# A change to a kernel

A Trainium2 kernel in raw Bass for eight cores. Each change is traced through the code before it is run; then its result is given, and at the end why.

## The inputs

From the reference program:

~~~python
kernel_name = 'mk_prb_d2_jaxref_r8_cfa3c7'
~~~

The reference program's inputs, by name, type and shape, before any split over the cores:

~~~text
L0_attn_hidden_states: float32 [16, 256, 128]
L0_attn_qkv_w: float32 [384, 128]
L0_attn_q_norm_w: float32 [128]
L0_attn_k_norm_w: float32 [128]
L0_attn_lr_proj_w: float32 [12, 128]
L0_attn_lr_proj_b: float32 [12]
L0_attn_w0: float32 [4, 64, 32]
L0_attn_w1: float32 [4, 32, 64]
L0_attn_w2: float32 [4, 64, 32]
L0_ffn_wqkv: float32 [2, 128, 1536]
L0_ffn_q_scale: float32 [2, 64]
L0_ffn_k_scale: float32 [2, 64]
L0_ffn_wo: float32 [2, 512, 128]
L0_ffn_ln_g: float32 [2, 128]
L0_ffn_ln_b: float32 [2, 128]
L0_ffn_w1: float32 [2, 128, 682]
L0_ffn_b1: float32 [2, 682]
L0_ffn_w2: float32 [2, 341, 128]
L0_ffn_b2: float32 [2, 128]
L1_attn_Wq: float32 [128, 128]
L1_attn_bq: float32 [128]
L1_attn_Wk: float32 [128, 128]
L1_attn_bk: float32 [128]
L1_attn_Wv: float32 [128, 128]
L1_attn_bv: float32 [128]
L1_attn_Wo: float32 [128, 128]
L1_attn_bo: float32 [128]
L1_ffn_gate_w: float32 [8, 128]
L1_ffn_w1: float32 [8, 512, 128]
L1_ffn_b1: float32 [8, 512]
L1_ffn_w2: float32 [8, 128, 512]
L1_ffn_b2: float32 [8, 128]
~~~

## The kernel

This version passes the check below. Parts that the changes do not touch are left out, as marked.

~~~python
import math
from contextlib import ExitStack
import concourse.bass as bass
from concourse import mybir
F32 = mybir.dt.float32
F32R = mybir.dt.float32r
BF16 = mybir.dt.bfloat16
U32 = mybir.dt.uint32
ALU = mybir.AluOpType
ACT = mybir.ActivationFunctionType
AX_X = mybir.AxisListType.X
P = 128
CORES = 8
B, S, D = 16, 256, 128
SLOTS = B // CORES
TILES = S // P
NT = SLOTS * TILES
NH, DH, DHID = 4, 32, 64
DEPTH, HEADS, DIM_HEAD, WINDOW = 2, 8, 64, 64
INNER = HEADS * DIM_HEAD
HID = int(D * 4 * 2 / 3)
HALF = HID + HID % 2
CH = [(c * P, min(P, HID - c * P)) for c in range((HID + P - 1) // P)]
EXPERTS, HIDDEN = 8, 512
EC = HIDDEN // P
COMP, TOP_K = 4, 64
SC = S // COMP
ROUNDS = TOP_K // 8
BIG = 3.0e38
LN_EXP = "natural_log_exp_and_others"
LN_SCALE = 2.0 ** 16
TABLE_COLS = dict(rot_cos=TILES * 2 * DIM_HEAD, rot_sin=TILES * 2 * DIM_HEAD, qk_scale=DEPTH * 2 * DIM_HEAD,
                  band=TILES * P)
FW_COLS = dict(fw_q=P, q_norm=P, fw_gate=P, fw_up=P, fw_down=2 * 2 * DH)
NCH = len(CH)
SMALL_COLS = dict(b1a=DEPTH * NCH, b1g=DEPTH * NCH, b2=DEPTH, ln_g=DEPTH, ln_b=DEPTH, a_bq=1, a_bk=1,
                  m_b1=EXPERTS * EC, iota8=EXPERTS, m_gate=EXPERTS, causal=P, a_bv=P, a_bo=P,
                  a_wq=P, a_wk=P, a_wv=P, a_wo=P)
def layer_beats(l):
    return [(name, l, t) for name, t in (
        ("qk", 0), ("norm", 0), ("qk", 1), ("unit", 0), ("norm", 1), ("rot", 0), ("v", 0), ("unit", 1),
        ("v", 1), ("rot", 1), ("turn", 0), ("sim", 0), ("turn", 1), ("exp", 0),  ("sim", 1),
        ("exp", 1), ("turn_p", 0), ("pv", 0), ("turn_p", 1), ("mean", 0), ("pv", 1), ("turn_o", 0), ("mean", 1), ("turn_o", 1),
        ("wo", 0), ("ln", 0),
        ("ln_out", 0), ("gate", 0), ("product", 0), ("down", 0))]
MAIN = ([("start", 0, 0), ("turn_x", 0, 0)] + [beat for l in range(DEPTH) for beat in layer_beats(l)]
        + [("x1", 0, 0), ("y", 0, 0), ("project", 0, 0), ("compress", 0, 0)])
ATTENTION = ([("scores", 0, t) for t in range(TILES)] + [("top", 0, r) for r in range(ROUNDS)]
             + [(name, t, 0) for t in range(TILES) for name in ("sparse", "soft", "mix", "turn_w")]
             + [("attend", 0, 0), ("attend_out", 0, 0)])
MIXTURE = ([("route", 0, 0), ("up", 0, 0), ("combine", 0, 0), ("up", 0, 1), ("turn_comb", 0, 0), ("up", 1, 0),
            ("expert_bias", 0, 0), ("out", 0, 0), ("add", 0, 0)]
           + [beat for e in range(1, EXPERTS) for beat in
              [("up", e, 1)] + [("up", e + 1, 0)] * (e + 1 < EXPERTS) + [("out", e, 0), ("add", e, 0)]])
FAST_WEIGHTS = [("fw_q", 0, 0), ("fw_norm", 0, 0), ("fw_turn", 0, 0), ("fw_up", 0, 0), ("fw_act", 0, 0), ("fw_down", 0, 0)]
SPLITS = ([("split_w1", l, h) for l in range(DEPTH) for h in range(2)] + [("split_qkv", DEPTH - 1, k) for k in range(3)]
          + [("split_up", e, 0) for e in range(EXPERTS)])
STRANDS = {"a": (0, MAIN), "b": (1, MAIN), "f": (1, FAST_WEIGHTS), "p": (0, ATTENTION), "q": (1, ATTENTION),
           "m": (0, MIXTURE), "n": (1, MIXTURE), "w": (0, SPLITS)}
TURNS = {
    "PE": "aaabbfaaaaaaaaaafffaaffbaabbbbbbaaaaaaaaaabbabbababaabbaaabbaaaabbaabbbbbbbaabababbaabbbaabbbbaabbaaaaaabbababbbabbaaabbabbabbbbpbpmmmmmbmmbmmmbbbmmmmbmbmqqmmmnnnnmmmnnnmnnnnmmmnnnmnnnnnmmmnnnnmnqqqqqqqqqqqqnnppppppppppppmmmnnnnnqqqqppppnpqpnnqmnabmnwwwwwwwwwwwwwww",
    "DVE": "aabbaaffaaaafaaaafffaaaaabbaaaaabbaaabbbbaaaabbbbaaabbbaaaabbbbbabbbaaabbbbaabbaabaaabbbbbaaaaaaaabbbbbaaaabbbbbaaaaabbbbbbbbaammmbbbbppppmmmmpbbmmbbbmmmmppbbnnnmmmmqqqqqmmmmqnnnnppnnpqnnnnqmmmmqqnnnnnnnnqqqpppmmmmnnnnppppqqqqnnnnnnnnmmmmpppqqqmmmnnnwwwwwwwwwwwwwww",
    "Activation": "aaabbfaafaaaaaafaafaabaaaabbaaaaaaabbbbabbabbaabbaababbbaabbaaaabbbbbaabbaabbaabbabaaabbaabbaaaaabbbbabbaabbbabbbaaabbaabbbbbmbppbmmmmbbmmmmmbbbmbmmmmbnqqmmmmnnnnmmmmnnnnnnmmmnnnnppppppppppmnnnnqqqqqqqqqqnnnnmmmmqqqqppppnnnnnnnppmmmqqpqnnnnabffpqmmnnwwwwwwwwwwwwwww",
    "Pool": "aaaaaaaaaaaawwwwwwwwwwbbbbbbbbaaaaaaaaaaaaaaaaabbbbaaaaaaaaaaaaabbbbbbbbbbbbbbbbbwwbbbbbbbbbbbbbaaaaaaaaaaaaaaaaawwwaaaaabbbbbbbbbbbbbbbbbbbbbbpppppppppppqppppqqqqqqqqqqqqqqaabbffffffpppppqqqqqmmmmmmmmmmmmmmmmmmmmmmmmmmmmmmmmmmmmnnnnnnnnnnnnnnnnnnnnnnnnnnnnnnnnnnnn",
}
def beats(turns):
    rest = {strand: iter(todo) for strand, (_, todo) in STRANDS.items()}
    order = [(STRANDS[strand][0], *next(rest[strand])) for strand in turns]
    assert len(order) == sum(len(todo) for _, todo in STRANDS.values())
    return order
def build(nc, x_d, out_d, w):
    ctx = ExitStack()
    with ctx:
        def sb(name, shape, dt=F32):
            return ctx.enter_context(nc.sbuf_tensor(name, shape, dt))
        def sem(name):
            return ctx.enter_context(nc.semaphore(name))
        def parts(packed, cols):
            out, at = {}, 0
            for name, n in cols.items():
                out[name] = packed[:, at:at + n]
                at += n
            return out
# ... lines 84 to 88 left out
        bandb = sb("bandb", [P, TILES, P], BF16)
        tab_cos = sb("tab_cos", [P, DEPTH, TILES, 2, DIM_HEAD])
        tab_sin = sb("tab_sin", [P, DEPTH, TILES, 2, DIM_HEAD])
        third = sb("third", [P, 3])
        wqkv0 = sb("wqkv0", [P, 3 * INNER])
        wqkv1_hi, wqkv1_lo = (sb(n, [P, 3 * INNER], F32R) for n in ("wqkv1_hi", "wqkv1_lo"))
        wo = sb("wo", [P, DEPTH, INNER // P, P])
        w1_hi, w1_lo = (sb(n, [P, DEPTH, 2 * HALF], F32R) for n in ("w1_hi", "w1_lo"))
        w2 = sb("w2", [P, DEPTH, NCH, P])
        a_bqs = sb("a_bqs", [P, 1])
        m_w1_hi, m_w1_lo = (sb(n, [P, EXPERTS, HIDDEN], F32R) for n in ("m_w1_hi", "m_w1_lo"))
# ... lines 100 to 103 left out
        rot_sin = table["rot_sin"].rearrange("p (t a n) -> p t a n", t=TILES, a=2)
        qk_scale = table["qk_scale"].rearrange("p (l n) -> p l n", l=DEPTH)
        qk_scale_halves = table["qk_scale"].rearrange("p (l a n) -> p l a n", l=DEPTH, a=2)
        fwc = parts(fast, FW_COLS)
        fw_q, q_norm, fw_gate, fw_up = fwc["fw_q"], fwc["q_norm"], fwc["fw_gate"], fwc["fw_up"]
        fw_down = fwc["fw_down"].rearrange("p (a n) -> p a n", a=2)
        col = parts(small, SMALL_COLS)
        b1a = col["b1a"].rearrange("p (l c) -> p l c", l=DEPTH)
        b1g = col["b1g"].rearrange("p (l c) -> p l c", l=DEPTH)
        m_b1 = col["m_b1"].rearrange("p (e c) -> p e c", e=EXPERTS)
        b2, ln_g, ln_b, a_bq, a_bk = col["b2"], col["ln_g"], col["ln_b"], col["a_bq"], col["a_bk"]
        iota8, m_gate, causal, a_bv, a_bo = col["iota8"], col["m_gate"], col["causal"], col["a_bv"], col["a_bo"]
        a_wq, a_wk, a_wv, a_wo = col["a_wq"], col["a_wk"], col["a_wv"], col["a_wo"]
        x0 = sb("x0", [P, NT, P])
        stats = sb("stats", [P, NT, 6])
        meanvar = sb("meanvar", [P, NT, 2])
        rstd = sb("rstd", [P, NT])
        vareps = sb("vareps", [P, NT])
        newt = sb("newt", [P, NT, 16])
        ln_root = sb("ln_root", [P, 1])
        fw_n = sb("fw_n", [P, NT + NT * NH])
        fw_r = sb("fw_r", [P, NT + NT * NH])
        fw_t = sb("fw_t", [P, NT + NT * NH])
        qk_n = sb("qk_n", [P, NT, 16])
        xn = sb("xn", [P, NT, P])
        xT = sb("xT", [P, SLOTS, S])
        hT = sb("hT", [P, SLOTS, S + 1])
        AT = 2
        x_hi = sb("x_hi", [P, SLOTS, S + AT], F32R)
        x_lo = sb("x_lo", [P, SLOTS, S + AT], F32R)
        res = sb("res", [P, NT, P])
        ms0 = sb("ms0", [P, NT])
        hs0 = sb("hs0", [P, NT, NH])
        hr0 = sb("hr0", [P, NT, NH])
        bufA = sb("bufA", [P, NT, 16, DIM_HEAD])
        bufB = sb("bufB", [P, NT, 16, DIM_HEAD])
# ... lines 140 to 148 left out
        oT = oT.rearrange("p s (k n) -> p s k n", k=4)
        x1, yn = (tables[:, k * NT * P:(k + 1) * NT * P].rearrange("p (n d) -> p n d", n=NT) for k in range(2))
        y_out = fast[:, 0:NT * P].rearrange("p (n d) -> p n d", n=NT)
        yT = sb("yT", [P, SLOTS, S])
# ... lines 153 to 166 left out
        def by_tile(n):
            nonlocal at
            at += TILES * n
            both = inB[:, :, at - TILES * n:at].rearrange("p s (t n) -> p s t n", t=TILES)
            return [both[:, j // TILES, j % TILES] for j in range(NT)]
        raw, wrk, csc = by_tile(S + SC), by_tile(S), by_tile(S)
        at = 0
        def by_sequence(n):
            nonlocal at
            at += n
            return inC[:, :, at - n:at]
# ... lines 178 to 184 left out
        th = inB[:, 1, 0:2 * NT * P].rearrange("p (s a n) -> p s a n", s=SLOTS, a=2)
        w1 = inC[:, 1, 0:DEPTH * 2 * HALF].rearrange("p (l n) -> p l n", l=DEPTH)
        wqkv1 = qkT[:, 1].rearrange("p c n -> p (c n)")[:, 0:3 * INNER]
        m_w1 = m_w2[:].rearrange("p e c n -> p e (c n)")
        ps = [ctx.enter_context(nc.psum_tensor(f"ps{s}", [P, 4, 512], F32)) for s in range(SLOTS)]
        psf = ps[1]
        EXPERT_OUT, MISC = 2, 3
# ... lines 192 to 207 left out
        hi_ready lo_ready h2_ready
        var_ready rstd_ready sc_done raw_ready top_ready cm_ready cmax_ready sp_ready ex_ready pw_ready
        pwT_done pwT_ready h_done relu_done eo_done acc_done""".split()
        gs = {n: [sem(f"{n}{s}") for s in range(SLOTS)] for n in names}
        weights_split = sem("weights_split")
        SPLIT_X = [("hn", 0), ("h", 1), ("hn", 1), ("y", 0)]
        MLP_PRODUCTS = ("x1T", "h2_tokens", "hnT", "gates", "hidden", "x2T")
        MLP_SUMS = ("h2", "hn", "gated", "x2")
        def unit(l, t):
            return TILES * l + t + 1
        def product(l, what):
            return len(MLP_PRODUCTS) * l + MLP_PRODUCTS.index(what) + 1
        def summed(l, what):
            return len(MLP_SUMS) * l + MLP_SUMS.index(what) + 1
        def split(what, l):
            return SPLIT_X.index((what, l)) + 1
        slots, tiles = range(SLOTS), range(TILES)
        def stream(s):
            return ps[s][:, 0, S:2 * S]
        def tok(t):
            return slice(t * P, (t + 1) * P)
        block = ctx.enter_context(nc.Block())
        @block.sync
        def _(sp):
            def load(name, dst, src):
                sp.dma_start(dst, src).then_inc(loaded[name], 16)
            xv = x_d.rearrange("b (t p) d -> b p t d", p=P)
            ov = out_d.rearrange("b (t p) d -> b p t d", p=P)
            sp.dma_start(x0[:, 0:TILES], xv[0]).then_inc(x_loaded[0], 16)
            load("wqk0", wqkv0[:, 0:2 * INNER], w["wqkv"][0][:, 0:2 * INNER])
            sp.dma_start(x0[:, TILES:2 * TILES], xv[1]).then_inc(x_loaded[1], 16)
            load("fast", fast[:], w["fast"])
            load("wv0", wqkv0[:, 2 * INNER:], w["wqkv"][0][:, 2 * INNER:])
            load("small", small[:], w["small"])
            load("wo", wo[:], w["wo"].rearrange("l (j p) n -> p l j n", p=P))
            load("w1", w1, w["w1"])
            for c, (o, n) in enumerate(CH):
                load("w2", w2[0:n, :, c, :], w["w2"][:, o:o + n, :].rearrange("l p n -> p l n"))
            load("wqkv1", wqkv1, w["wqkv"][1])
            load("m_w1", m_w1, w["m_w1"])
            load("m_b2", m_b2[:], w["m_b2"])
            def mix_values(l, s):
                if l > 0:
                    sp.wait_ge(gs["o_done"][s], unit(l - 1, 1))
                for t in tiles:
                    sp.wait_ge(gs["v_ready"][s], unit(l, t))
                    r = slice(64 * (1 - t), 64 * (2 - t))
                    sp.dma_start(vmix[r, s], v[r, s, t]).then_inc(loaded[f"vmix{s}"], 16)
            for s in slots:
                mix_values(0, s)
            mix_values(1, 0)
            sp.wait_ge(weights_split, len(SPLITS))
            load("m_w2", m_w2[:], w["m_w2"])
            mix_values(1, 1)
            for s in slots:
                sp.wait_ge(g["out_ready"], s + 1)
                sp.dma_start(ov[s], y_out[:, TILES * s:TILES * (s + 1)]).then_inc(stored, 16)
            sp.wait_ge(stored, 16 * SLOTS)
        @block.gpsimd
        def _(pool):
            n_link = 0
            def link(ins):
                nonlocal n_link
                n_link += 1
                ins.then_inc(pool_link, 1)
                pool.wait_ge(pool_link, n_link)
            pool.wait_ge(loaded["ident"], 16)
            nc.gpsimd.tensor_copy(identb[:], ident[:]).then_inc(identb_ready, 1)
            pool.wait_ge(loaded["tables"], 16)
            for l in range(DEPTH):
                nc.gpsimd.tensor_tensor(tab_cos[:, l].rearrange("p t a n -> p t (a n)"), rot_cos,
                                        qk_scale[:, l].unsqueeze(1).to_broadcast([P, TILES, 2 * DIM_HEAD]), ALU.mult)
                for h in range(2):
                    here, there = slice(32 * h, 32 * h + 32), slice(32 * (1 - h), 32 * (2 - h))
                    last = nc.gpsimd.tensor_tensor(tab_sin[:, l, :, :, here], rot_sin[:, :, :, here],
                                                   qk_scale_halves[:, l, :, there].unsqueeze(1).to_broadcast([P, TILES, 2, 32]), ALU.mult)
                last.then_inc(tab_ready, 1)
                if l == 0:
                    nc.gpsimd.tensor_copy(bandb[:].rearrange("p t n -> p (t n)"), table["band"]).then_inc(band_ready, 1)
            pool.wait_ge(loaded["small"], 16)
            nc.gpsimd.tensor_scalar(a_bqs[:], a_bq, float(D) ** -0.5, None, ALU.mult).then_inc(a_bqs_ready, 1)
            def sin_part(l, s, t, part):
                j, hs = TILES * s + t, slice(HEADS * part, HEADS * (part + 1))
                tab = tab_sin[:, l, t, part].rearrange("p (a n) -> p a n", a=2).unsqueeze(1).to_broadcast([P, HEADS, 2, DIM_HEAD // 2])
                halves = bufB[:, j, hs].rearrange("p h (a n) -> p h a n", a=2)
                return nc.gpsimd.tensor_tensor(bufA[:, j, hs].rearrange("p h (a n) -> p h a n", a=2), halves[:, :, ::-1], tab, ALU.mult)
            def split_weight(hi, lo, weight):
                nc.gpsimd.tensor_tensor(lo, weight, hi.bitcast(F32), ALU.subtract).then_inc(weights_split, 1)
            nc.gpsimd.dma_start(w1_hi[:], w["w1"]).then_inc(loaded["w1_hi"], 16)
            nc.gpsimd.dma_start(wqkv1_hi[:], w["wqkv"][1]).then_inc(loaded["wqkv1_hi"], 16)
            nc.gpsimd.dma_start(m_w1_hi[:], w["m_w1"]).then_inc(loaded["m_w1_hi"], 16)
            def beat(s, name, a, t):
                j = TILES * s + t
                if name == "split_qkv":
                    pool.wait_ge(loaded["wqkv1"], 16)
                    pool.wait_ge(loaded["wqkv1_hi"], 16)
                    n = slice(INNER * t, INNER * (t + 1))
                    split_weight(wqkv1_hi[:, n], wqkv1_lo[:, n], wqkv1[:, n])
                if name == "split_w1":
                    pool.wait_ge(loaded["w1"], 16)
                    pool.wait_ge(loaded["w1_hi"], 16)
                    n = slice(HALF * t, HALF * (t + 1))
                    split_weight(w1_hi[:, a, n], w1_lo[:, a, n], w1[:, a, n])
                if name == "split_up":
                    pool.wait_ge(loaded["m_w1"], 16)
                    pool.wait_ge(loaded["m_w1_hi"], 16)
                    split_weight(m_w1_hi[:, a], m_w1_lo[:, a], m_w1[:, a])
                if name == "ln_out":
                    pool.wait_ge(gs["hnT_ready"][s], a + 1)
                    nc.gpsimd.tensor_tensor(x_lo[:, s, AT:], hnT[:, s], x_hi[:, s, AT:].bitcast(F32), ALU.subtract
                                            ).then_inc(gs["lo_ready"][s], 1)
                if name == "y":
                    pool.wait_ge(g["yT_ready"], s + 1)
                    link(nc.gpsimd.tensor_copy(x_hi[:, s, AT:], yT[:, s]))
                    nc.gpsimd.tensor_tensor(x_lo[:, s, AT:], yT[:, s], x_hi[:, s, AT:].bitcast(F32), ALU.subtract
                                            ).then_inc(gs["lo_ready"][s], 1)
                if name == "norm" and t == 0:
                    pool.wait_ge(tab_ready, a + 1)
                    pool.wait_ge(gs["qc_ready"][s], a + 1)
                    pool.wait_ge(gs["qkn_ready"][s], unit(a, t))
                    sin_part(a, s, t, 0)
                if name == "rot":
                    pool.wait_ge(gs["qn_ready"][s], unit(a, t))
                    if t == 1:
                        sin_part(a, s, t, 0)
                    sin_part(a, s, t, 1).then_inc(gs["r_ready"][s], 1)
                if name == "scores":
                    pool.wait_ge(gs["raw_ready"][s], t + 1)
                    pool.nop(nofuse=True)
                    if t == 1:
                        nc.gpsimd.tensor_copy(csc[j][:, 0:P], raw[j][:, 0:P])
                    nc.gpsimd.tensor_tensor(csc[j][:, tok(t)], raw[j][:, tok(t)], causal, ALU.add).then_inc(gs["cm_ready"][s], 1)
                if name == "sparse":
                    j = TILES * s + a
                    pool.wait_ge(gs["top_ready"][s], a + 1)
                    link(nc.gpsimd.tensor_tensor(wrk[j], wrk[j], raw[j][:, 0:S], ALU.subtract))
                    pool.nop(nofuse=True)
                    link(nc.gpsimd.tensor_scalar(wrk[j], wrk[j], 0.0, None, ALU.is_lt))
                    nc.gpsimd.tensor_tensor(wrk[j], wrk[j], raw[j][:, 0:S], ALU.mult).then_inc(gs["sp_ready"][s], 1)
            for step in beats(TURNS["Pool"]):
                beat(*step)
        @block.scalar
        def _(act):
            act.dma_start(ident[:], w["ident"]).then_inc(loaded["ident"], 16)
            act.dma_start(tables[:], w["tables"]).then_inc(loaded["tables"], 16)
            nc.scalar.preload_act_table_set(LN_EXP)
            act.wait_ge(memsets_done, 1)
            n_link = 0
            def rsqrt(out, x, scale, bias, ready):
                nonlocal n_link
                n_link += 1
                nc.scalar.activation(out, x, ACT.Ln, scale=scale).then_inc(act_link, 1)
                act.wait_ge(act_link, n_link)
                nc.scalar.activation(out, out, ACT.Exp, scale=-0.5, bias=bias).then_inc(ready, 1)
            def ln_root_of(s, k):
                act.wait_ge(gs["var_ready"][s], k + 1)
                js = slice(TILES * s, TILES * (s + 1))
                rsqrt(rstd[:, js], vareps[:, js], 1.0, 0.0, gs["rstd_ready"][s])
            def beat(s, name, a, t):
                j, bank = TILES * s + t, ps[s]
                if name == "start":
                    ln_root_of(s, 0)
                if name == "turn_x":
                    act.wait_ge(g["xnT_done"], s + 1)
                    nc.scalar.copy(hT[0:64, s, 0:S], bank[0:64, 0, 0:S])
                    nc.scalar.copy(hT[64:128, s, 1:S + 1], bank[64:128, 0, 0:S]).then_inc(g["hT_ready"], 1)
                    nc.scalar.copy(xT[:, s, :], bank[:, 0, 0:S]).then_inc(g["xT_ready"], 1)
                if name == "fw_q":
                    for u in slots:
                        act.wait_ge(g["q0_done"], u + 1)
                        for i in tiles:
                            last = nc.scalar.activation(q0s[:, TILES * u + i], psf[:, 2 * u + 1, tok(i)], ACT.Square, scale=float(D) ** -0.5,
                                                        accum_out=ms0[:, TILES * u + i:TILES * u + i + 1])
                        last.then_inc(g["q0_sq"], 1)
                if name == "fw_norm":
                    act.wait_ge(g["fwn_ready"], 1)
                    rsqrt(fw_r[:], fw_n[:], LN_SCALE, ln_root[:], g["fwr_ready"])
                if name == "fw_turn":
                    for u in slots:
# ... lines 387 to 401 left out
                if name == "norm":
                    act.wait_ge(gs["qkn_ready"][s], unit(a, t))
                    rsqrt(ssq[:, j], qk_n[:, j], LN_SCALE, ln_root[:], gs["qkr_ready"][s])
                if name == "v":
                    act.wait_ge(gs["v_done"][s], unit(a, t))
                    by_heads = bank[:, t, :].rearrange("p (h n) -> p h n", n=DIM_HEAD)
                    nc.scalar.copy(v[:, s, t, :, 0:DIM_HEAD], by_heads).then_inc(gs["v_ready"][s], 1)
                if name == "turn":
                    if (s, a, t) == (1, 0, 0):
                        act.wait_ge(weights_split, SPLITS.index(("split_qkv", DEPTH - 1, 2)) + 1)
                    act.wait_ge(gs["qkT_done"][s], unit(a, t))
                    nc.scalar.copy(qkT[:, s, :, tok(t)], bank[:, 2 * t:2 * t + 2, :].rearrange("p a (b n) -> p (a b) n", n=P)
# ... lines 414 to 422 left out
                                bufB[:, j].rearrange("p a b -> p (a b)")[:, h * P:(h + 1) * P],
                                bank[:, 2 * t + h // 4, P * (h % 4):P * (h % 4) + P], ACT.Exp,
                                scale=q_factor[:, j, head:head + 1],
                                bias=ssq[:, j, 8 + h:9 + h])
                    last.then_inc(gs["p_ready"][s], 1)
                if name == "turn_p":
                    act.wait_ge(gs["pT_done"][s], unit(a, t))
                    nc.scalar.copy(bufC[:, j].rearrange("p (a h) n -> p a (h n)", a=2), bank[:, 2 * t:2 * t + 2, :]
                                   ).then_inc(gs["pT_ready"][s], 1)
                if name == "turn_o":
                    act.wait_ge(gs["oT_done"][s], unit(a, t))
                    nc.scalar.copy(oT[:, s, :, tok(t)], bank[:, 2 * t, :].rearrange("p (b n) -> p b n", n=P)).then_inc(gs["oT_ready"][s], 1)
                if name == "wo":
                    act.wait_ge(gs["mlp_product"][s], product(a, "x1T"))
                    nc.scalar.copy(hT[0:64, s, 0:S], stream(s)[0:64]).then_inc(gs["h2_ready"][s], 1)
                if name == "ln":
                    ln_root_of(s, 1 + a)
                if name == "ln_out":
                    act.wait_ge(loaded["small"], 16)
                    act.wait_ge(gs["mlp_product"][s], product(a, "hnT"))
                    nc.scalar.activation(x_hi[:, s, AT:], bank[:, 0, 0:S], ACT.Identity, bias=ln_b[:, a:a + 1],
                                         scale=ln_g[:, a:a + 1]).then_inc(gs["hi_ready"][s], 1)
                    nc.scalar.activation(hnT[:, s, :], bank[:, 0, 0:S], ACT.Identity, bias=ln_b[:, a:a + 1],
                                         scale=ln_g[:, a:a + 1]).then_inc(gs["hnT_ready"][s], 1)
                if name == "gate":
                    act.wait_ge(gs["mlp_product"][s], product(a, "gates"))
                    for c, (o, n) in enumerate(CH):
                        if c == 2:
                            act.wait_ge(gs["mlp_product"][s], product(a, "hidden"))
                        src = bank[0:n, 1, c * S:(c + 1) * S] if c < 2 else bank[0:n, 2, 0:S]
                        last = nc.scalar.activation(ge[0:n, s, c, :], src, ACT.Gelu, bias=b1g[0:n, a, c:c + 1])
                    last.then_inc(gs["gelu_ready"][s], 1)
                    nc.scalar.preload_act_table_set(LN_EXP)
                if name == "down" and a < DEPTH - 1:
                    act.wait_ge(gs["mlp_product"][s], product(a, "x2T"))
                    nc.scalar.activation(x_hi[0:64, s, 0:S], stream(s)[0:64], ACT.Identity, bias=b2[0:64, a:a + 1]
                                         ).then_inc(gs["hi_ready"][s], 1)
                if name == "x1":
                    ln_root_of(s, 1 + DEPTH)
                if name == "y":
                    act.wait_ge(g["yTp_done"], s + 1)
                    nc.scalar.copy(yT[:, s, :], bank[:, MISC, 0:S]).then_inc(g["yT_ready"], 1)
                if name == "project":
                    act.wait_ge(a_bqs_ready, 1)
                    act.wait_ge(g["proj_done"], s + 1)
                    nc.scalar.activation(a_kT[:, s, 0:S], bank[:, 0, S:2 * S], ACT.Identity, bias=a_bk)
                    nc.scalar.activation(a_qT[:, s, :], bank[:, 0, 0:S], ACT.Identity, bias=a_bqs[:], scale=float(D) ** -0.5
                                         ).then_inc(g["qk1_ready"], 1)
                if name == "scores":
                    act.wait_ge(gs["sc_done"][s], t + 1)
                    nc.scalar.copy(raw[j][:, :], bank[:, 1 - t, 0:S + SC]).then_inc(gs["raw_ready"][s], 1)
                if name == "route":
                    act.wait_ge(g["logit_ready"], s + 1)
                    js = slice(TILES * s, TILES * (s + 1))
                    nc.scalar.activation(g_e[:, js], g_l[:, js], ACT.Exp).then_inc(g["e_ready"], 1)
                if name == "turn_comb":
                    act.wait_ge(g["combT_done"], s + 1)
# ... lines 480 to 500 left out
                if name == "attend":
                    act.wait_ge(g["at_done"], s + 1)
                    nc.scalar.copy(a_oT[:, s, :], bank[:, MISC, S:2 * S]).then_inc(g["at_ready"], 1)
            for step in beats(TURNS["Activation"]):
                beat(*step)
        @block.vector
        def _(dve):
            n_link = 0
            found, replaced = {}, {}
            def linked(ins):
                nonlocal n_link
                n_link += 1
                ins.then_inc(dve_link, 1)
                return n_link
            def link(ins):
                dve.wait_ge(dve_link, linked(ins))
            def vt(out, a, b, op):
                return nc.vector.tensor_tensor(out, a, b, op)
            def after_wait(op, *args, **kw):
                dve.nop(nofuse=True)
                return op(*args, **kw)
            nc.vector.memset(hT[64:128, :, 0:1], 0.0)
            nc.vector.memset(third[:, 0:2], 1.0 / 3.0)
            nc.vector.memset(third[:, 2:3], 1.0 / (3.0 * COMP))
            nc.vector.memset(v[:, :, :, :, DIM_HEAD:].rearrange("p s t h n -> p (s t h) n"), 1.0)
            nc.vector.memset(ln_root[:], 0.5 * math.log(LN_SCALE)).then_inc(memsets_done, 1)
            dve.wait_ge(memsets_done, 1)
            for part in (x_hi, x_lo):
                nc.vector.tensor_copy(part[64:128, :, 0:1], hT[64:128, :, 0:1])
            def newton(y, x, t):
                link(nc.vector.scalar_tensor_tensor(t, y, -0.5, y, ALU.mult, ALU.mult))
                link(vt(t, t, x, ALU.mult))
                return nc.vector.scalar_tensor_tensor(y, t, 1.5, y, ALU.add, ALU.mult)
            def moments(s, src):
                js = [TILES * s + t for t in tiles]
                for t, j in enumerate(js):
                    last = nc.vector.bn_stats(stats[:, j, :], src(t))
                link(last)
                for j in js:
                    last = after_wait(nc.vector.bn_aggr, meanvar[:, j, :], stats[:, j, :])
                link(last)
                r = slice(js[0], js[-1] + 1)
                nc.vector.tensor_scalar(vareps[:, r], meanvar[:, r, 1], 1e-5, None, ALU.add).then_inc(gs["var_ready"][s], 1)
            def normalise(s, k, src, dst, ready):
                dve.wait_ge(gs["rstd_ready"][s], k + 1)
                r = slice(TILES * s, TILES * (s + 1))
                link(newton(rstd[:, r], vareps[:, r], newt[:, r, 0]))
                for t in tiles:
                    j = TILES * s + t
                    last = nc.vector.tensor_scalar(dst[:, j], src(t), meanvar[:, j, 0:1], rstd[:, j:j + 1],
                                                   ALU.subtract, ALU.mult)
                last.then_inc(ready, 1)
            def split_h(s):
                for r, n in ((slice(0, 64), slice(0, S)), (slice(64, 128), slice(1, S + 1))):
                    last = vt(x_lo[r, s, n], xT[r, s], x_hi[r, s, n].bitcast(F32), ALU.subtract)
                last.then_inc(gs["lo_ready"][s], 1)
            def cos_part(l, s, t, part):
                j = TILES * s + t
                if t == 1:
                    return vt(bufC[:, j].rearrange("p (a h) n -> p a h n", a=2), bufB[:, j].rearrange("p (a h) n -> p a h n", a=2),
                              tab_cos[:, l, t].unsqueeze(2).to_broadcast([P, 2, HEADS, DIM_HEAD]), ALU.mult)
                hs = slice(HEADS * part, HEADS * (part + 1))
                return vt(bufC[:, j, hs], bufB[:, j, hs],
                          tab_cos[:, l, t, part].unsqueeze(1).to_broadcast([P, HEADS, DIM_HEAD]), ALU.mult)
            def by_head(ap):
                return ap.rearrange("p a b -> p (a b)").rearrange("p (h n) -> p h n", h=HEADS)
            def beat(s, name, a, t):
                j, bank = TILES * s + t, ps[s]
                js = slice(TILES * s, TILES * (s + 1))
                if name == "start":
                    dve.wait_ge(x_loaded[s], 16)
# ... lines 572 to 574 left out
                if name == "fw_norm":
                    dve.wait_ge(loaded["fast"], 16)
                    for u in slots:
                        dve.wait_ge(g["q0_sq"], u + 1)
                        us = slice(TILES * u, TILES * (u + 1))
                        last = vt(q0[:, us], psf[:, 2 * u + 1, 0:S].rearrange("p (t n) -> p t n", t=TILES),
                                  q_norm.unsqueeze(1).to_broadcast([P, TILES, P]), ALU.mult)
# ... lines 582 to 587 left out
                if name == "fw_turn":
                    dve.wait_ge(g["fwr_ready"], 1)
                    link(newton(fw_r[:], fw_n[:], fw_t[:]))
                    rrb = fw_r[:, 0:NT].unsqueeze(2).to_broadcast([P, NT, NH])
                    link(vt(hs0[:], hs0[:], fw_r[:, NT:].rearrange("p (t h) -> p t h", t=NT), ALU.mult))
# ... lines 593 to 596 left out
                    for u in slots:
                        us = slice(TILES * u, TILES * (u + 1))
                        vt(q0s[:, us].rearrange("p t (h n) -> p (t h) n", h=NH), q0[:, us].rearrange("p t (h n) -> p (t h) n", h=NH),
                           hr0[:, us].rearrange("p t h -> p (t h)").unsqueeze(2).to_broadcast([P, TILES * NH, DH]), ALU.mult
# ... lines 601 to 610 left out
                if name == "fw_down":
                    for u in slots:
                        dve.wait_ge(g["o0_done"], u + 1)
                        us = slice(TILES * u, TILES * (u + 1))
                        vt(res[:, us], psf[:, 2 * u + 1, 0:S].rearrange("p (t n) -> p t n", t=TILES), x0[:, us], ALU.add
                           ).then_inc(g["res_ready"], 1)
                if name == "norm":
                    if (s, a, t) == (1, 0, 0):
                        dve.wait_ge(weights_split, SPLITS.index(("split_w1", DEPTH - 1, 1)) + 1)
                    dve.wait_ge(gs["qk_sq"][s], unit(a, t))
                    link(nc.vector.tensor_reduce(qk_n[:, j], bufA[:, j], AX_X, ALU.add))
# ... lines 622 to 626 left out
                if name == "unit":
                    dve.wait_ge(gs["qkr_ready"][s], unit(a, t))
                    dve.wait_ge(gs["qkn_ready"][s], unit(a, t))
                    link(newton(ssq[:, j], qk_n[:, j], newt[:, j]))
                    if t == 1:
                        vt(bufB[:, j], bank[:, 2:4, :].rearrange("p a (h n) -> p (a h) n", n=DIM_HEAD),
# ... lines 633 to 659 left out
                if name == "wo":
                    dve.wait_ge(gs["mlp_product"][s], product(a, "x1T"))
                    nc.vector.tensor_copy(hT[64:128, s, 1:S + 1], stream(s)[64:128]).then_inc(gs["mlp_sum"][s], 1)
                if name == "ln":
                    dve.wait_ge(gs["mlp_product"][s], product(a, "h2_tokens"))
                    moments(s, lambda i: bank[:, 3, tok(i)])
# ... lines 666 to 676 left out
                if name == "down":
                    dve.wait_ge(gs["mlp_product"][s], product(a, "x2T"))
                    if a < DEPTH - 1:
                        nc.vector.tensor_scalar(x_hi[64:128, s, 1:S + 1], stream(s)[64:128], b2[64:128, a:a + 1], None, ALU.add)
                        dve.wait_ge(gs["hi_ready"][s], split("h", a + 1))
                    nc.vector.tensor_scalar(xT[:, s], stream(s), b2[:, a:a + 1], None, ALU.add).then_inc(gs["mlp_sum"][s], 1)
                    if a < DEPTH - 1:
                        dve.wait_ge(gs["mlp_sum"][s], summed(a, "x2"))
                        split_h(s)
                if name == "x1":
                    dve.wait_ge(g["x2tok_done"], s + 1)
                    moments(s, lambda i: bank[:, 1, tok(i)])
                if name == "y":
                    normalise(s, 1 + DEPTH, lambda i: bank[:, 1, tok(i)], yn, g["y_ready"])
                if name == "project":
                    vt(x1[:, js], bank[:, 1, 0:S].rearrange("p (j n) -> p j n", n=P), a_bo.unsqueeze(1).to_broadcast([P, TILES, P]), ALU.add).then_inc(g["x1b_ready"], 1)
                    dve.wait_ge(g["proj_done"], s + 1)
                    nc.vector.tensor_copy(g_l[:, js], bank[:, MISC, S:S + TILES * EXPERTS].rearrange("p (t e) -> p t e", t=TILES))
                    vt(a_v[:, s], bank[:, EXPERT_OUT, 0:S].rearrange("p (t n) -> p t n", t=TILES),
                       a_bv.unsqueeze(1).to_broadcast([P, TILES, P]), ALU.add)
# ... lines 697 to 700 left out
                if name == "route":
# ... lines 702 to 706 left out
                    link(last)
                    nc.vector.tensor_copy(g_f[:, js], g_i[:, js])
                    vt(g_l[:, js], g_l[:, js], g_m[:, js, 0:1].to_broadcast([P, TILES, EXPERTS]), ALU.subtract).then_inc(g["logit_ready"], 1)
                if name == "combine":
                    dve.wait_ge(g["e_ready"], s + 1)
                    io = iota8.unsqueeze(1).to_broadcast([P, TILES, EXPERTS])
                    vt(comb[:, js], io, g_f[:, js, 0:1].to_broadcast([P, TILES, EXPERTS]), ALU.is_equal)
                    link(vt(g_m[:, js], io, g_f[:, js, 1:2].to_broadcast([P, TILES, EXPERTS]), ALU.is_equal))
                    link(vt(comb[:, js], comb[:, js], g_m[:, js], ALU.add))
                    link(vt(comb[:, js], comb[:, js], g_e[:, js], ALU.mult))
                    link(nc.vector.tensor_reduce(g_s[:, js], comb[:, js], AX_X, ALU.add))
                    link(after_wait(nc.vector.reciprocal, g_s[:, js], g_s[:, js]))
                    vt(comb[:, js], comb[:, js], g_s[:, js].unsqueeze(2).to_broadcast([P, TILES, EXPERTS]), ALU.mult
                       ).then_inc(g["comb_ready"], 1)
                if name == "expert_bias":
                    dve.wait_ge(g["b2_done"], s + 1)
                    dve.wait_ge(g["x1b_ready"], s + 1)
                    vt(y_out[:, js], bank[:, MISC, 0:S].rearrange("p (j n) -> p j n", n=P), x1[:, js], ALU.add).then_inc(g["acc0_ready"], 1)
                if name == "add":
                    dve.wait_ge(gs["eo_done"][s], a + 1)
# ... lines 727 to 771 left out
                if name == "attend_out":
                    dve.wait_ge(g["wo_done"], s + 1)
                    dve.wait_ge(gs["acc_done"][s], EXPERTS - 1)
                    vt(y_out[:, js], bank[:, MISC, 0:S].rearrange("p (t n) -> p t n", t=TILES), y_out[:, js], ALU.add
                       ).then_inc(g["att_added"], 1)
            for step in beats(TURNS["DVE"]):
                beat(*step)
        @block.tensor
        def _(pe):
            def mm(out, a, b, start=True, stop=True, shared=False):
                return nc.tensor.matmul(out, a, b, start=start, stop=stop, skip_group_check=shared)
            def turn(out, a):
                return nc.tensor.transpose(out, a, ident[:])
            def turn_onto(out, a, start, stop, shared=False):
                return nc.tensor.matmul(out, a, ident[:], start=start, stop=stop, is_transpose=True, skip_group_check=shared)
            def mm_parts(products, lo_arrives=lambda: None):
                for out, a_hi, a_lo, b_hi, b_lo, x in products:
                    mm(out, a_hi, b_hi, stop=False)
                    early = (a_hi, b_lo) if x == "a" else (a_lo, b_hi)
                    mm(out, *early, start=False, stop=False)
                lo_arrives()
                for out, a_hi, a_lo, b_hi, b_lo, x in products:
                    late = (a_lo, b_hi) if x == "a" else (a_hi, b_lo)
                    last = mm(out, *late, start=False)
                return last
# ... lines 797 to 799 left out
            def beat(s, name, a, t):
# ... lines 801 to 819 left out
                if name == "fw_up":
                    for u in slots:
                        pe.wait_ge(g["qT0_ready"], u + 1)
                        for i in range(2):
                            r = slice(64 * i, 64 * i + 64)
                            mm(psf[:, 2 * u + i, 0:S], fw_gate[r, :], q0T[r, u, :])
                        for i in range(2):
                            r = slice(64 * i, 64 * i + 64)
                            last = mm(psf[:, 2 * u + i, S:2 * S], fw_up[r, :], q0T[r, u, :])
                        last.then_inc(g["gu_done"], 1)
# ... lines 830 to 836 left out
                if name == "qk":
                    if t == 0:
# ... lines 839 to 844 left out
                        else:
                            pe.wait_ge(weights_split, SPLITS.index(("split_qkv", a, 2)) + 1)
                            pe.wait_ge(gs["mlp_sum"][s], summed(a - 1, "x2"))
                            pe.wait_ge(gs["hi_ready"][s], split("h", a))
                    heads = [slice(0, INNER), slice(INNER, 2 * INNER)]
                    if a == 0:
                        for k, n in enumerate(heads):
# ... lines 852 to 856 left out
                if name == "v":
                    pe.wait_ge(gs["qc_ready"][s], a + 1)
                    if t == 1:
                        pe.wait_ge(gs["qn_ready"][s], unit(a, 0))
                    n = slice(2 * INNER, 3 * INNER)
                    if a == 0:
                        pe.wait_ge(loaded["wv0"], 16)
# ... lines 864 to 908 left out
                if name == "pv":
# ... lines 910 to 913 left out
                    for i in range(4):
                        for h in range(2):
                            hd = 2 * i + h
                            at = slice((DIM_HEAD + 1) * (hd % 4), (DIM_HEAD + 1) * (hd % 4 + 1))
                            for k in range(2):
                                r = slice(64 * k, 64 * k + 64)
# ... lines 920 to 950 left out
                    def hidden(half, c):
                        o, n = CH[c]
                        n += n % 2
                        at = (2, (1 - half) * S) if c == 2 else (1 if half else 3, c * S)
                        units = slice(half * HALF + o, half * HALF + o + n)
                        return (bank[0:n, at[0], at[1]:at[1] + S], w1_hi[:, a, units], w1_lo[:, a, units],
                                x_hi[:, s, AT:], x_lo[:, s, AT:], "b")
# ... lines 958 to 967 left out
                if name == "x1":
                    pe.wait_ge(g["res_ready"], s + 1)
                    for i in tiles:
                        mm(bank[:, 1, tok(i)], ident[:], res[:, TILES * s + i], start=(i == 0), stop=False)
                    pe.wait_ge(gs["mlp_sum"][s], summed(DEPTH - 1, "x2"))
                    for i in tiles:
                        last = turn_onto(bank[:, 1, tok(i)], xT[:, s, tok(i)], start=False, stop=(i == TILES - 1))
# ... lines 975 to 1076 left out
def kernel(**inputs):
# ... lines 1078 to 1083 left out
    def rows(array, *shape):
        return np.broadcast_to(array, (P, *shape)).reshape(P, -1)
    def by_tile(array):
        return array.reshape(TILES, P, -1).transpose(1, 0, 2).reshape(P, -1)
    def packed(cols, pieces):
        out = np.zeros((P, sum(cols.values())), np.float32)
        at = 0
        for name, n in cols.items():
            piece = pieces[name]
            assert piece.shape == (P, n), (name, piece.shape)
            out[:, at:at + n] = piece
            at += n
        return out
# ... lines 1097 to 1131 left out
    for name, value in w.items():
        arrays["in_" + name] = np.ascontiguousarray(value)
        aps[name] = nc.dram_tensor("in_" + name, value.shape, mybir.dt.from_np(value.dtype), kind="ExternalInput").ap()
    x_d = nc.dram_tensor("x", (SLOTS, S, D), mybir.dt.float32, kind="ExternalInput").ap()
    out_d = nc.dram_tensor("out", (SLOTS, S, D), mybir.dt.float32, kind="ExternalOutput").ap()
# ... lines 1137 to 1141 left out
~~~

## The check

Each version is built for the chip and then run in the instruction-level simulator with its race detector on. The run must end, and the outputs must be finite and agree with the reference within bounds. A version can fail by a data race, a semaphore race, a deadlock, NaN or inf, wrong values, a read of memory that it has not written, or a refusal by the build. The simulator fills memory that was never written with NaN and refuses most reads of bytes that still belong to an earlier tile.

## Change 1, to the kernel above

~~~diff
--- before.py
+++ after.py
@@ -58,10 +58,10 @@
 STRANDS = {"a": (0, MAIN), "b": (1, MAIN), "f": (1, FAST_WEIGHTS), "p": (0, ATTENTION), "q": (1, ATTENTION),
            "m": (0, MIXTURE), "n": (1, MIXTURE), "w": (0, SPLITS)}
 TURNS = {
-    "PE": "aaabbfaaaaaaaaaafffaaffbaabbbbbbaaaaaaaaaabbabbababaabbaaabbaaaabbaabbbbbbbaabababbaabbbaabbbbaabbaaaaaabbababbbabbaaabbabbabbbbpbpmmmmmbmmbmmmbbbmmmmbmbmqqmmmnnnnmmmnnnmnnnnmmmnnnmnnnnnmmmnnnnmnqqqqqqqqqqqqnnppppppppppppmmmnnnnnqqqqppppnpqpnnqmnabmnwwwwwwwwwwwwwww",
-    "DVE": "aabbaaffaaaafaaaafffaaaaabbaaaaabbaaabbbbaaaabbbbaaabbbaaaabbbbbabbbaaabbbbaabbaabaaabbbbbaaaaaaaabbbbbaaaabbbbbaaaaabbbbbbbbaammmbbbbppppmmmmpbbmmbbbmmmmppbbnnnmmmmqqqqqmmmmqnnnnppnnpqnnnnqmmmmqqnnnnnnnnqqqpppmmmmnnnnppppqqqqnnnnnnnnmmmmpppqqqmmmnnnwwwwwwwwwwwwwww",
-    "Activation": "aaabbfaafaaaaaafaafaabaaaabbaaaaaaabbbbabbabbaabbaababbbaabbaaaabbbbbaabbaabbaabbabaaabbaabbaaaaabbbbabbaabbbabbbaaabbaabbbbbmbppbmmmmbbmmmmmbbbmbmmmmbnqqmmmmnnnnmmmmnnnnnnmmmnnnnppppppppppmnnnnqqqqqqqqqqnnnnmmmmqqqqppppnnnnnnnppmmmqqpqnnnnabffpqmmnnwwwwwwwwwwwwwww",
-    "Pool": "aaaaaaaaaaaawwwwwwwwwwbbbbbbbbaaaaaaaaaaaaaaaaabbbbaaaaaaaaaaaaabbbbbbbbbbbbbbbbbwwbbbbbbbbbbbbbaaaaaaaaaaaaaaaaawwwaaaaabbbbbbbbbbbbbbbbbbbbbbpppppppppppqppppqqqqqqqqqqqqqqaabbffffffpppppqqqqqmmmmmmmmmmmmmmmmmmmmmmmmmmmmmmmmmmmmnnnnnnnnnnnnnnnnnnnnnnnnnnnnnnnnnnnn",
+    "PE": "aabbafaaaaaaaaaafffaaffaabaabbaabbbbaabbaaaaabbababaabbabbaaaaaabbaabbbbbbbaabababbaabaabbbbbbaaaabbaaabbaabbabbabbaaabbabbabbbbpbpmmmmmbmmbmmmbbbmmmmbmbmmmqqmnnnnmnnnnnnmmnnnnmmmmnnnnnmppppppppppppnnnmnnnnnmmnnnmmqqqqqqqqqqqqmmnppppnnnqqqqpqpmqnabmnwwwwwwwwwwwwwww",
+    "DVE": "baabaaffaaaafaaaaffaafaaabbbbaaaaaaaabbbbaaaabbaabbabbbaaaaabbbbbbbbaaabbbbaaaabbbaaabbbbbaaaaaaaabbbbbaaaabbbbbaaaabbbbbabbbaammmbbbbppppmmmmpbbmmbbbpmmmmpbbnnnmmmmqqqpppnnnnnnmmmmqqnnnnqqqpppnnnnmmmmqqnnnnmmmmnnnnnnnnqqqppppqqqqmmmmpppnnnnqqqmmmnnnwwwwwwwwwwwwwww",
+    "Activation": "aaabbfaafaaaaaafaafaaabaaabbaaaaaaabbbbbbabbaaabbaababbbaabbaaaaaabbbbbbaabbbaabbabaaabbaabbbbbbaaaaabbabbaababbbbbaaaaabbbbbmbppmmmmbbbmmmmmmbbbbmmmbmnqqmmmnnnmnnnnnnnppppppppppmmmmnnnmmmnnnnmnppnnnnnnnmmmqqqqqqqqqqppnnnnqqqqmmmmppnqqnnnpqabffpqmmnnwwwwwwwwwwwwwww",
+    "Pool": "baaaaaaaaaaaawwwwwbbbbbbbwwaaaaaaaaaaaaaaaaabbbbwwaaaaaaaaaaaaabbbbbbbbbbbbbbbbbbbbbbbbbbbbbbaaaaaaaaaaaaaaaaawwwwwwaaaaabbbbbbbbbbbbbbbbbbbbbbpppppppppppqqqqqqqqqqqqqqqppppaabbffffffpppppqqqqqmmmmmmmmmmmmmmmmmmmmmmmmmmmmmmmmmmmmnnnnnnnnnnnnnnnnnnnnnnnnnnnnnnnnnnnn",
 }
 def beats(turns):
     rest = {strand: iter(todo) for strand, (_, todo) in STRANDS.items()}
@@ -121,6 +121,7 @@
         vareps = sb("vareps", [P, NT])
         newt = sb("newt", [P, NT, 16])
         ln_root = sb("ln_root", [P, 1])
+        root = sb("root", [P, TILES])
         fw_n = sb("fw_n", [P, NT + NT * NH])
         fw_r = sb("fw_r", [P, NT + NT * NH])
         fw_t = sb("fw_t", [P, NT + NT * NH])
@@ -266,6 +267,7 @@
         @block.gpsimd
         def _(pool):
             n_link = 0
+            pool.wait_ge(memsets_done, 1)
             def link(ins):
                 nonlocal n_link
                 n_link += 1
@@ -296,8 +298,18 @@
             nc.gpsimd.dma_start(w1_hi[:], w["w1"]).then_inc(loaded["w1_hi"], 16)
             nc.gpsimd.dma_start(wqkv1_hi[:], w["wqkv"][1]).then_inc(loaded["wqkv1_hi"], 16)
             nc.gpsimd.dma_start(m_w1_hi[:], w["m_w1"]).then_inc(loaded["m_w1_hi"], 16)
+            def ln_root_of(s, k):
+                pool.wait_ge(gs["var_ready"][s], k + 1)
+                js = slice(TILES * s, TILES * (s + 1))
+                nc.gpsimd.tensor_tensor(rstd[:, js], vareps[:, js], root[:], ALU.pow).then_inc(gs["rstd_ready"][s], 1)
             def beat(s, name, a, t):
                 j = TILES * s + t
+                if name == "start":
+                    ln_root_of(s, 0)
+                if name == "ln":
+                    ln_root_of(s, 1 + a)
+                if name == "x1":
+                    ln_root_of(s, 1 + DEPTH)
                 if name == "split_qkv":
                     pool.wait_ge(loaded["wqkv1"], 16)
                     pool.wait_ge(loaded["wqkv1_hi"], 16)
@@ -359,14 +371,8 @@
                 nc.scalar.activation(out, x, ACT.Ln, scale=scale).then_inc(act_link, 1)
                 act.wait_ge(act_link, n_link)
                 nc.scalar.activation(out, out, ACT.Exp, scale=-0.5, bias=bias).then_inc(ready, 1)
-            def ln_root_of(s, k):
-                act.wait_ge(gs["var_ready"][s], k + 1)
-                js = slice(TILES * s, TILES * (s + 1))
-                rsqrt(rstd[:, js], vareps[:, js], 1.0, 0.0, gs["rstd_ready"][s])
             def beat(s, name, a, t):
                 j, bank = TILES * s + t, ps[s]
-                if name == "start":
-                    ln_root_of(s, 0)
                 if name == "turn_x":
                     act.wait_ge(g["xnT_done"], s + 1)
                     nc.scalar.copy(hT[0:64, s, 0:S], bank[0:64, 0, 0:S])
@@ -435,8 +441,6 @@
                 if name == "wo":
                     act.wait_ge(gs["mlp_product"][s], product(a, "x1T"))
                     nc.scalar.copy(hT[0:64, s, 0:S], stream(s)[0:64]).then_inc(gs["h2_ready"][s], 1)
-                if name == "ln":
-                    ln_root_of(s, 1 + a)
                 if name == "ln_out":
                     act.wait_ge(loaded["small"], 16)
                     act.wait_ge(gs["mlp_product"][s], product(a, "hnT"))
@@ -457,8 +461,6 @@
                     act.wait_ge(gs["mlp_product"][s], product(a, "x2T"))
                     nc.scalar.activation(x_hi[0:64, s, 0:S], stream(s)[0:64], ACT.Identity, bias=b2[0:64, a:a + 1]
                                          ).then_inc(gs["hi_ready"][s], 1)
-                if name == "x1":
-                    ln_root_of(s, 1 + DEPTH)
                 if name == "y":
                     act.wait_ge(g["yTp_done"], s + 1)
                     nc.scalar.copy(yT[:, s, :], bank[:, MISC, 0:S]).then_inc(g["yT_ready"], 1)
@@ -523,6 +525,7 @@
             nc.vector.memset(third[:, 0:2], 1.0 / 3.0)
             nc.vector.memset(third[:, 2:3], 1.0 / (3.0 * COMP))
             nc.vector.memset(v[:, :, :, :, DIM_HEAD:].rearrange("p s t h n -> p (s t h) n"), 1.0)
+            nc.vector.memset(root[:], -0.5)
             nc.vector.memset(ln_root[:], 0.5 * math.log(LN_SCALE)).then_inc(memsets_done, 1)
             dve.wait_ge(memsets_done, 1)
             for part in (x_hi, x_lo):
@@ -543,8 +546,6 @@
                 nc.vector.tensor_scalar(vareps[:, r], meanvar[:, r, 1], 1e-5, None, ALU.add).then_inc(gs["var_ready"][s], 1)
             def normalise(s, k, src, dst, ready):
                 dve.wait_ge(gs["rstd_ready"][s], k + 1)
-                r = slice(TILES * s, TILES * (s + 1))
-                link(newton(rstd[:, r], vareps[:, r], newt[:, r, 0]))
                 for t in tiles:
                     j = TILES * s + t
                     last = nc.vector.tensor_scalar(dst[:, j], src(t), meanvar[:, j, 0:1], rstd[:, j:j + 1],
~~~

### Trace

1. Hunks in order.
- `TURNS`: all four queues are reordered. DVE now begins `baab`; Pool begins with `b`.
- `root = sb("root", [P, TILES])`: a new SBUF buffer, 8 data bytes per partition.
- Pool gains `pool.wait_ge(memsets_done, 1)` before its first instruction.
- Pool gains `ln_root_of`, called at `start`, `ln` and `x1`. It reads `vareps` and `root`, writes `rstd`, and increments `rstd_ready[s]`.
- Activation loses `ln_root_of` and those three calls.
- DVE gains `memset(root[:], -0.5)`.
- `normalise` loses its `newton` refinement and that link.

2. Is `root` written before it is read? The memset stands before `memset(ln_root[:], ...).then_inc(memsets_done, 1)` on DVE. The Trainium skill's PSUM page calls VectorE's queue strict FIFO, so the increment stands for both memsets. Pool waits for 1 before everything else, and no DVE instruction before that increment waits on Pool. Closed.

3. Are the operands legal? `rstd[:, js]`, `vareps[:, js]` and `root[:]` are each [128, 2] fp32 in SBUF. No PSUM operand reaches GpSimd. The op is `ALU.pow`, and the Trainium skill does not say which engines take it. The printed rules contain nothing against it. The value is `vareps ** -0.5`, with `vareps` at least 1e-5, so neither zero nor a negative base arises from a variance. The Newton step refined exactly this quantity, so dropping it leaves the same quantity if pow is accurate.

4. Do the semaphore counts agree? For one slot, `moments` runs at start, ln 0, ln 1 and x1, giving `var_ready` 1, 2, 3, 4. Pool waits `k + 1` with k = 0, 1, 2, 3. Each call adds one to `rstd_ready`, and `normalise` waits `k + 1`, which is 4 at `y` with k = 1 + DEPTH = 3. Each slot has its own semaphores. Closed.

5. Can `vareps` or `rstd` be overwritten early? Pool writes `rstd` only after the next `var_ready`, which DVE emits after the earlier `normalise` and several links. DVE rewrites `vareps` only after a `normalise` that waited for Pool's `rstd_ready`. Both reuses are ordered.

6. Does `normalise` still see `rstd` without its link? It reads `rstd[:, j:j + 1]` as a pointer scalar. The writer is now Pool, whose engine-attached increment follows the write, and `dve.wait_ge(gs["rstd_ready"][s], k + 1)` stands directly ahead. `meanvar` was linked in `moments`. `newt` remains in use by `unit`. Closed.

7. DVE `baab`: b start, a start, a turn_x, b turn_x. Could a shared counter now be met by the wrong slot? `start` waits on `x_loaded[s]`, and `var_ready` is per slot. The lines following are left out (572 to 574). The printed pairs ln/ln_out and x1/y put `moments` in the first beat and `normalise` in the second. That pairing would keep the shared-counter order a then b, but the unseen lines decide it. PE begins `aabb` and Activation `aaabb`, so turn_x stays a before b there.

8. Indices in MAIN: layer 0 is 2 to 31, layer 1 is 32 to 61, x1 is 62, y is 63, for 66 in all. Pool runs b0; a0-11; w0-4; b1-7; w5-6; a12-28; b8-11; w7-8; a29-41; b12-41; a42-58; w9-14; a59-63; b42-63. The splits total 5 + 2 + 2 + 6 = 15 = `len(SPLITS)`.

9. Early trips: could Pool and DVE block each other? DVE b norm (index 3) needs `weights_split` 4. Pool reaches this after a rot 1 (index 11), which needs DVE a unit 1 (index 9). DVE issues a up to 16 before b2-5. Met. Activation's b turn 0 waits for 7, given by w6 after Pool b7, whose input is DVE b unit 0 (index 5). DVE issues b5 before a17-24. Met.

10. Layer 0 ln of a: Pool a27 follows b7 only. DVE runs b up to 9, then a25-28, so b rot 0's sum (index 7) has its input. b rot 1 on Pool follows a28, and DVE places b11 after a28. PE reaches a28 after b12, which is turn 0, and needs rot 0, not rot 1. No cycle.

11. Middle trip, ln of b in layer 0: Pool b27 stands behind a41, which needs `qn_ready[0]` from DVE a39. DVE issues a37-39 before b25-28. PE has issued a up to 38 before b19-20. PE a40 needs DVE a35, issued before DVE b17-24. No cycle.

12. Layer 1 ln of a: Pool a57 stands behind b41, which needs DVE b39. DVE runs b37-41, then a55-58. Activation's b36 precedes a51-55. PE b40 needs DVE b35, which precedes DVE a47-54. No cycle.

13. SP waits `weights_split` 15 before `mix_values(1, 1)`, so b's pv 1 of layer 1 (index 52) depends on Pool a58. PE issues a60-62 before b49. Activation issues a58 after b44, then a59, then b46-50, where b50 is a turn_p fed by PE b50 after a62. PE a62 needs DVE a61, issued after b46 and ahead of b51. The chain runs one way.

14. Last trip: Pool b57 and b62 stand behind a63, which needs `yT_ready` 1 from Activation a63. Activation issues this after b50, PE a63 after b50, and DVE a63 after b51. DVE b51 is mean 0, fed by PE b49. Met.

15. The `p` and `q` strands: Pool now runs p0-10, q0-14, p11-14. q sparse 1 thus precedes p sparse 1. DVE issues q up to 12 before p13-16, and the top rounds end at index 9, so q's input can come first. DVE q0-2 now precedes p7-9; the passing DVE string had q0-4 there with Pool's q scores 1 behind p sparse 1, a stricter nesting. Exact top waits are left out (727 to 771), as are several PE bank waits.

16. Other strands: the f beats on PE and DVE number six and finish before b's qk 0, protecting `psf = ps[1]`. Shared counters of p/q keep attend p before q on PE (p18, q18) and attend_out p before q on DVE.

17. Weighing: no cycle and no unordered access follows from the printed lines. The riskiest new access is DVE's direct read of Pool-written `rstd`, closed by the `rstd_ready` wait. Residual risk lies in `ALU.pow` on GpSimd, in slot 1's early `start`, and in bank interleavings behind unprinted waits. The forecast is a pass.

Verdict before the run: it passes the check (chance of passing: 80 in 100).

### Result

The version passed the check. It also gave the right result on a Trainium2 chip.

## Why change 1 passed

A near version deadlocked:

~~~text
DeadlockException: Deadlock detected!
simulate(): machine quiescent with 29 timeline(s) still parked — deadlock:
  core 0 I-114: parked on SemWait { wait: SyncWait { sync_type: semaphore, id: 171, ant_name: Some("qkn_ready0"), wait_mode: sem_ge_imm, wait_value: Some(1), wait_reg: None }, receive_overhead_ns: 35 }
  core 0 I-1514: parked on SemWait { wait: SyncWait { sync_type: semaphore, id: 129, ant_name: Some("xn_ready"), wait_mode: sem_ge_imm, wait_value: Some(2), wait_reg: None }, receive_overhead_ns: 29 }
[cut]
~~~

From that version to this one:

~~~diff
--- before.py
+++ after.py
@@ -59,8 +59,8 @@
            "m": (0, MIXTURE), "n": (1, MIXTURE), "w": (0, SPLITS)}
 TURNS = {
-    "PE": "aaabbfaaaaaaaaaafffaaffbaabbbbbbaaaaaaaaaabbabbababaabbaaabbaaaabbaabbbbbbbaabababbaabbbaabbbbaabbaaaaaabbababbbabbaaabbabbabbbbpbpmmmmmbmmbmmmbbbmmmmbmbmqqmmmnnnnmmmnnnmnnnnmmmnnnmnnnnnmmmnnnnmnqqqqqqqqqqqqnnppppppppppppmmmnnnnnqqqqppppnpqpnnqmnabmnwwwwwwwwwwwwwww",
-    "DVE": "aabbaaffaaaafaaaafffaaaaabbaaaaabbaaabbbbaaaabbbbaaabbbaaaabbbbbabbbaaabbbbaabbaabaaabbbbbaaaaaaaabbbbbaaaabbbbbaaaaabbbbbbbbaammmbbbbppppmmmmpbbmmbbbmmmmppbbnnnmmmmqqqqqmmmmqnnnnppnnpqnnnnqmmmmqqnnnnnnnnqqqpppmmmmnnnnppppqqqqnnnnnnnnmmmmpppqqqmmmnnnwwwwwwwwwwwwwww",
-    "Activation": "aaabbfaafaaaaaafaafaabaaaabbaaaaaaabbbbabbabbaabbaababbbaabbaaaabbbbbaabbaabbaabbabaaabbaabbaaaaabbbbabbaabbbabbbaaabbaabbbbbmbppbmmmmbbmmmmmbbbmbmmmmbnqqmmmmnnnnmmmmnnnnnnmmmnnnnppppppppppmnnnnqqqqqqqqqqnnnnmmmmqqqqppppnnnnnnnppmmmqqpqnnnnabffpqmmnnwwwwwwwwwwwwwww",
-    "Pool": "aaaaaaaaaaaawwwwwwwwwwbbbbbbbbaaaaaaaaaaaaaaaaabbbbaaaaaaaaaaaaabbbbbbbbbbbbbbbbbwwbbbbbbbbbbbbbaaaaaaaaaaaaaaaaawwwaaaaabbbbbbbbbbbbbbbbbbbbbbpppppppppppqppppqqqqqqqqqqqqqqaabbffffffpppppqqqqqmmmmmmmmmmmmmmmmmmmmmmmmmmmmmmmmmmmmnnnnnnnnnnnnnnnnnnnnnnnnnnnnnnnnnnnn",
+    "PE": "aabbafaaaaaaaaaafffaaffaabaabbaabbbbaabbaaaaabbababaabbabbaaaaaabbaabbbbbbbaabababbaabaabbbbbbaaaabbaaabbaabbabbabbaaabbabbabbbbpbpmmmmmbmmbmmmbbbmmmmbmbmmmqqmnnnnmnnnnnnmmnnnnmmmmnnnnnmppppppppppppnnnmnnnnnmmnnnmmqqqqqqqqqqqqmmnppppnnnqqqqpqpmqnabmnwwwwwwwwwwwwwww",
+    "DVE": "baabaaffaaaafaaaaffaafaaabbbbaaaaaaaabbbbaaaabbaabbabbbaaaaabbbbbbbbaaabbbbaaaabbbaaabbbbbaaaaaaaabbbbbaaaabbbbbaaaabbbbbabbbaammmbbbbppppmmmmpbbmmbbbpmmmmpbbnnnmmmmqqqpppnnnnnnmmmmqqnnnnqqqpppnnnnmmmmqqnnnnmmmmnnnnnnnnqqqppppqqqqmmmmpppnnnnqqqmmmnnnwwwwwwwwwwwwwww",
+    "Activation": "aaabbfaafaaaaaafaafaaabaaabbaaaaaaabbbbbbabbaaabbaababbbaabbaaaaaabbbbbbaabbbaabbabaaabbaabbbbbbaaaaabbabbaababbbbbaaaaabbbbbmbppmmmmbbbmmmmmmbbbbmmmbmnqqmmmnnnmnnnnnnnppppppppppmmmmnnnmmmnnnnmnppnnnnnnnmmmqqqqqqqqqqppnnnnqqqqmmmmppnqqnnnpqabffpqmmnnwwwwwwwwwwwwwww",
+    "Pool": "baaaaaaaaaaaawwwwwbbbbbbbwwaaaaaaaaaaaaaaaaabbbbwwaaaaaaaaaaaaabbbbbbbbbbbbbbbbbbbbbbbbbbbbbbaaaaaaaaaaaaaaaaawwwwwwaaaaabbbbbbbbbbbbbbbbbbbbbbpppppppppppqqqqqqqqqqqqqqqppppaabbffffffpppppqqqqqmmmmmmmmmmmmmmmmmmmmmmmmmmmmmmmmmmmmnnnnnnnnnnnnnnnnnnnnnnnnnnnnnnnnnnnn",
 }
 def beats(turns):
~~~

The change moves `ln_root_of` from Activation to Pool, so slot 1's first `rstd` depends on where Pool places beat `b` 0. With the earlier strings, Pool issued `a` 0 to 11 and ten `w` beats before `b` 0. DVE began `aabbaa`: `a` 0, `a` 1, `b` 0, `b` 1. Its `b` 1 is slot 1's first normalisation, which needs `rstd_ready` 1 from Pool's `b` 0.

Pool could not reach that beat. Its `a` 3 waits at `pool.wait_ge(gs["qkn_ready"][s], unit(a, t))`, value 1, and DVE supplies it in its own `a` 3, queued behind `b` 1. That is a cycle between two in-order instruction streams. Both waits are printed. The call of `normalise` for k = 0 and the increment of `qkn_ready` stand in left-out lines, and their beats are inferred.

The message fits. I-114 is parked on `qkn_ready0` for 1. That is Pool's `a` 3: Activation's own `a` 3 stands behind its `b` 1, which waits for `xnT_done` 2, and DVE's wait for it, in `unit`, stands behind DVE's `b` 1. I-1514 is parked on `xn_ready` for 2, likely PE's slot-1 transpose; that wait line is not printed.

The printed Pool string begins `baaaaaaaaaaaa`, so slot 1's power runs first, and DVE begins `baab`, so `var_ready1` is the first one produced. Pool's `a` 0 then serves DVE's `a` 1, DVE's `b` 1 finds its count, and DVE reaches `a` 3. In the passing kernel before the change, Activation's `aaabb` ran `b` 0 ahead of its own `a` 3, which protected the same DVE order.

The trace in hindsight. Steps 9 to 14 carried the forecast with a sound interleaving walk, but none traced the dependence that mattered: DVE `b` 1 on Pool `b` 0 against Pool `a` 3. Step 8 listed Pool's leading `b0`, step 7 listed `baab` and asked only about shared counters, and step 17 left slot 1's early `start` as residual risk.

Step 15 is false in "the passing DVE string had q0-4 there": that string issues q0-5 before p7.

The result settles that GpSimd `ALU.pow` builds and is accurate enough without the Newton step, in the simulator and on the chip. Steps 7 and 15 rested partly on left-out lines. Step 7 also calls the pair ln/ln_out printed, but DVE's `ln_out` is left out; only its `ln`, `x1` and `y` are printed.

To carry over. When a beat's work moves to another engine in a kernel with fixed per-engine orders, trace its first increment for each slot through the new engine's queue, and check that no earlier wait there needs a beat queued behind the consumer.
